# A change to a kernel

A Trainium2 kernel in raw Bass. Each change is traced through the code before it is run; then its result is given, and at the end why.

## The inputs

From the reference program:

~~~python
kernel_name = 'mk_macaron_d1_jaxref_r8_fdc018'
_drawn_inputs = setup_inputs
def setup_inputs(seed: int=0):
    np.random.seed(seed)
    _w = jnp.asarray
    def _L0_attn_setup():
        import jax, jax.numpy as jnp
        import numpy as np
        D_MODEL = 256
        N_HEADS = 16
        HEAD_DIM = D_MODEL // N_HEADS
        key = jax.random.key(seed)
        ks = jax.random.split(key, 5)
        b, l, d = (2, 256, D_MODEL)
        x = jax.random.normal(ks[0], (b, l, d), dtype=jnp.float32)
        s_qkv = 1.0 / np.sqrt(d)
        W_qkv = jax.random.uniform(ks[1], (3 * d, d), dtype=jnp.float32, minval=-s_qkv, maxval=s_qkv)
        b_qkv = jax.random.uniform(ks[2], (3 * d,), dtype=jnp.float32, minval=-s_qkv, maxval=s_qkv)
        W_out = jax.random.uniform(ks[3], (d, d), dtype=jnp.float32, minval=-s_qkv, maxval=s_qkv)
        b_out = jax.random.uniform(ks[4], (d,), dtype=jnp.float32, minval=-s_qkv, maxval=s_qkv)
        return {'x': x, 'W_qkv': W_qkv, 'b_qkv': b_qkv, 'W_out': W_out, 'b_out': b_out}
    _L0_attn_in = _L0_attn_setup()
    def _L0_ffn_setup():
        import jax, jax.numpy as jnp
        import numpy as np
        HIDDEN = 256
        N_EXPERTS = 8
        N_SHARED = 2
        TOP_K = 2
        MOE_FF = 176
        SHARED_FF = N_SHARED * MOE_FF
        SCALE = 2.5
        BATCH, SEQ = (2, 128)
        key = jax.random.key(seed)
        ks = jax.random.split(key, 8)
        s = 0.02
        return {'hidden_states': jax.random.normal(ks[0], (BATCH, SEQ, HIDDEN), jnp.float32), 'gate_w': jax.random.normal(ks[1], (N_EXPERTS, HIDDEN), jnp.float32) * s, 'shared_wg': jax.random.normal(ks[2], (SHARED_FF, HIDDEN), jnp.float32) * s, 'shared_wu': jax.random.normal(ks[3], (SHARED_FF, HIDDEN), jnp.float32) * s, 'shared_wd': jax.random.normal(ks[4], (HIDDEN, SHARED_FF), jnp.float32) * s, 'exp_wg': jax.random.normal(ks[5], (N_EXPERTS, MOE_FF, HIDDEN), jnp.float32) * s, 'exp_wu': jax.random.normal(ks[6], (N_EXPERTS, MOE_FF, HIDDEN), jnp.float32) * s, 'exp_wd': jax.random.normal(ks[7], (N_EXPERTS, HIDDEN, MOE_FF), jnp.float32) * s}
    _L0_ffn_in = _L0_ffn_setup()
    _d = {'L0_attn_x': _L0_attn_in['x'], 'L0_attn_W_qkv': _L0_attn_in['W_qkv'], 'L0_attn_b_qkv': _L0_attn_in['b_qkv'], 'L0_attn_W_out': _L0_attn_in['W_out'], 'L0_attn_b_out': _L0_attn_in['b_out'], 'L0_ffn_gate_w': _L0_ffn_in['gate_w'], 'L0_ffn_shared_wg': _L0_ffn_in['shared_wg'], 'L0_ffn_shared_wu': _L0_ffn_in['shared_wu'], 'L0_ffn_shared_wd': _L0_ffn_in['shared_wd'], 'L0_ffn_exp_wg': _L0_ffn_in['exp_wg'], 'L0_ffn_exp_wu': _L0_ffn_in['exp_wu'], 'L0_ffn_exp_wd': _L0_ffn_in['exp_wd']}
    _x0 = _d['L0_attn_x']
    _d['L0_attn_x'] = jax.random.normal(jax.random.fold_in(jax.random.key(seed), 1), (4, 1024, 256), dtype=_x0.dtype)
    del _x0
    return _d
def setup_inputs(seed=0):
    import zlib
    import numpy as np
    out = dict(_drawn_inputs(seed))
    spreads = {}
    factors = {'L0_ffn_shared_wg': 2.873,
     'L0_ffn_shared_wu': 2.839,
     'L0_ffn_shared_wd': 2.84,
     'L0_ffn_gate_w': 3.099,
     'L0_ffn_exp_wg': 2.689}
    for name, (base, spread) in spreads.items():
        noise = np.random.default_rng([zlib.crc32(name.encode()), seed]).standard_normal(out[name].shape)
        drawn = base * np.exp(spread * noise) if base else spread * noise
        out[name] = jnp.asarray(drawn.astype(out[name].dtype))
    for name, factor in factors.items():
        out[name] = (out[name] * factor).astype(out[name].dtype)
    return out
~~~

## The kernel

This version passes the check below. Parts that the changes do not touch are left out, as marked.

~~~python
from contextlib import ExitStack
import concourse.bass as bass
from concourse import mybir
ALU = mybir.AluOpType
ACT = mybir.ActivationFunctionType
AX = mybir.AxisListType
F32 = mybir.dt.float32
F32R = mybir.dt.float32r
BF16 = mybir.dt.bfloat16
F16 = mybir.dt.float16
I32 = mybir.dt.int32
U32 = mybir.dt.uint32
ds = bass.ds
P = 128
TOP_K = 2
PARTS = 3
ROUTED_SCALE = 2.5
HALF = 0.5
EPS = 1e-5
def steps(eng, total, unroll):
    for n in range(unroll):
        yield n, n
    with eng.Fori(1, total // unroll - 1) as i:
        for k in range(unroll):
            yield i * unroll + k, k
    for n in range(total - unroll, total):
        yield n, n % unroll
# ... lines 28 to 33 left out
def semaphores(nc, stack, tag):
    made = []
    def clear():
        nc.clear_and_free_semaphores(made)
        nc.all_engine_barrier()
    def sem(name):
        made.append(nc.alloc_semaphore(f"{tag}_{name}"))
        return made[-1]
    stack.callback(clear)
    return sem
class Shapes:
    def __init__(self, x, w_up, w_down, gate):
        self.B, self.L, self.D = x.shape
        self.T = self.B * self.L
        self.NT = self.T // P
        self.NC = self.D // P
        self.NU = w_up.shape[1]
        self.E = gate.shape[1]
        self.NS = self.NU - self.E
        self.FF = w_up.shape[2] // 2
        self.NJ = self.T * TOP_K // P + self.E
# ... lines 55 to 62 left out
        self.G = self.HEADS // 4
        assert self.NS == 2 and self.NC == 2 and P // 2 < self.FA <= P and self.NT % 4 == 0 and self.NJ % 4 == 0
def feed_forward(nc, tag, S, X, ST, MV, ident, w_up, w_down, w_shared, gate, xn_dram, y_dram, out_dram):
    D, NT, NS, FF, E, NJ = S.D, S.NT, S.NS, S.FF, S.E, S.NJ
    with ExitStack() as ctx:
        def sb(name, shape, dt=F32):
            return ctx.enter_context(nc.sbuf_tensor(f"{tag}_{name}", shape, dt))
# ... lines 70 to 72 left out
        RSTD = sb("RSTD", [P, NT])
# ... lines 74 to 76 left out
        with ExitStack() as inner:
            W = inner.enter_context(nc.sbuf_tensor(f"{tag}_W", [P, E, S.BLOCK], F32R))
# ... lines 79 to 84 left out
def front_stage(nc, tag, S, X, ST, MV, ident, w_up, w_down, w_shared, gate, xn_dram,
                W, WU, WS, RSTD, OFF, W12, slots_u, tok_u, unit_i):
    D, NT, NS, FF, E, NJ = S.D, S.NT, S.NS, S.FF, S.E, S.NJ
    FA, FB = S.FA, S.FB
    NG = NT * TOP_K
    NW = NT // 4
# ... lines 91 to 97 left out
    RING = 3
    with ExitStack() as c1:
        sem = semaphores(nc, c1, f"{tag}1")
        def sb(name, shape, dt=F32):
            return c1.enter_context(nc.sbuf_tensor(f"{tag}1_{name}", shape, dt))
        def ps(name, shape):
            return c1.enter_context(nc.psum_tensor(f"{tag}1_{name}", shape, F32))
# ... lines 105 to 107 left out
        XN = sb("XN", [P, 2, 4, D])
# ... lines 109 to 169 left out
        consts = sem("consts")
        chain = sem("chain")
        gate_w = sem("gate_w")
        rstd_in = sem("rstd_in")
        rstd_out = sem("rstd_out")
# ... lines 175 to 200 left out
        def x_part(part, q):
            cols = slice(part * 8 * P, (part + 1) * 8 * P)
# ... lines 203 to 237 left out
        def _(pool):
            nc.gpsimd.iota(prio_i[:, :], pattern=[[-1, E]], base=E, channel_multiplier=0).then_inc(consts, 1)
            nc.gpsimd.iota(row_i[:, :], pattern=[[1, P]], base=0, channel_multiplier=0).then_inc(consts, 1)
            nc.gpsimd.iota(id_i[:, :, :], pattern=[[0, TOP_K], [P, NT]], base=-S.T // 2,
                           channel_multiplier=1).then_inc(consts, 1)
# ... lines 243 to 245 left out
            nc.gpsimd.affine_select(out=lower_t[:, :], in_=ones_b[:, :], compare_op=ALU.is_gt, fill=0.0,
                                    base=0, pattern=[[1, P]], channel_multiplier=-1).then_inc(consts, 1)
# ... lines 248 to 266 left out
            def h_low(w, m):
                pool.wait_ge(hh_done, HC * w + m + 1)
                nc.gpsimd.tensor_tensor(hs[1][:, w, m, :], H[:, (HC * w + m) % 2, :],
                                        hs[0][:, w, m, :].bitcast(F32), ALU.subtract).then_inc(hl_pool, 1)
# ... lines 271 to 282 left out
        def _(act):
            for h in range(2):
                act.wait_ge(rstd_in, h + 1)
                cols = RSTD[:, h * NT // 2:(h + 1) * NT // 2]
# ... lines 287 to 293 left out
            def keep_xn(q):
                act.wait_ge(xn_ready, 4 * q + 4)
                act.dma_start(xn_dram[q * 4 * P:(q + 1) * 4 * P, :].rearrange("(i p) d -> p i d", p=P),
                              XN[:, q % 2, :, :]).then_inc(xn_out[q % 2], 16)
# ... lines 298 to 314 left out
            def h_high(w, m):
                n = HC * w + m
                act.wait_ge(h_ready, n + 1)
                nc.scalar.activation(hs[0][0:CHUNKS[m][1], w, m, :], H[0:CHUNKS[m][1], n % 2, :],
                                     ACT.Copy).then_inc(hh_done, 1)
            def expert_high(n):
# ... lines 321 to 323 left out
                nc.scalar.activation(W[:, e, S.UH:S.UH + 4 * FF], raw[b][:, 0:4 * FF], ACT.Copy).then_inc(expert_hi, 1)
# ... lines 325 to 366 left out
        def _(dve):
            count = [0]
            def link(ins):
                count[0] += 1
                ins.then_inc(chain, 1)
                dve.wait_ge(chain, count[0])
# ... lines 373 to 380 left out
            def aggregate(h):
# ... lines 382 to 384 left out
                nc.vector.tensor_scalar(RSTD[:, h * NT // 2:(h + 1) * NT // 2], MV[:, h * NT // 2:(h + 1) * NT // 2, 1],
                                        EPS, None, ALU.add).then_inc(rstd_in, 1)
            def invert(h):
                dve.wait_ge(rstd_out, h + 1)
                cols = RSTD[:, h * NT // 2:(h + 1) * NT // 2]
                link(nc.vector.reciprocal(cols, cols))
# ... lines 391 to 398 left out
            def x_low(q, j):
                dve.wait_ge(xh_done, 2 * q + j + 1)
                cols = slice(j * 2 * P, (j + 1) * 2 * P)
                nc.vector.tensor_tensor(x_part(1, q)[:, :, cols], ps_x[j][:, :].rearrange("p (c n) -> p c n", c=2),
                                        x_part(0, q)[:, :, cols].bitcast(F32), ALU.subtract).then_inc(xl_done, 1)
# ... lines 404 to 416 left out
            def add_shared(n):
                dve.wait_ge(y_done, n + 1)
                x_t = X[:, 2 * n:2 * n + 2, :]
                nc.vector.scalar_tensor_tensor(x_t, ps_y[n % 2][:, :].rearrange("p (i d) -> p i d", i=2), HALF, x_t,
                                               ALU.mult, ALU.add).then_inc(x_done, 1)
            def constants():
                dve.wait_ge(consts, 6)
# ... lines 424 to 429 left out
                nc.vector.memset(W[FB:2 * FB, :, S.BL:S.BL + D].bitcast(F32), 0.0).then_inc(cleared, 1)
# ... lines 431 to 439 left out
            def choose(k):
# ... lines 441 to 446 left out
                else:
                    nc.vector.tensor_tensor(SEL[:, :, :].rearrange("p e t -> p t e"), OH[:, 0, :, :],
                                            OH[:, 1, :, :], ALU.add).then_inc(sel_done, 1)
# ... lines 450 to 494 left out
            def one_hot(n):
# ... lines 496 to 509 left out
                nc.vector.tensor_tensor(split(TSEL[:, n % 2, CH // 2:CH, :]), split(EQT[:, n % 2, CH // 2:CH, :]),
                                        each(id_h[:, n * CH + CH // 2:(n + 1) * CH, :], NJ), ALU.mult).then_inc(rows, 1)
# ... lines 512 to 554 left out
        def _(pe):
# ... lines 556 to 593 left out
            def down(w):
                pe.wait_ge(hl_pool, 2 * w + 2)
                pe.wait_ge(hl_dve, w + 1)
                plan = split_passes(HC)
                for pair in range(2):
                    if w >= 1:
                        pe.wait_ge(x_done, 2 * w + pair - 1)
                    for i in range(2):
                        at = (2 * pair + i) * P
                        for n, (m, a, b) in enumerate(plan):
                            used = CHUNKS[m][1]
                            last = nc.tensor.matmul(ps_y[pair][:, i * D:(i + 1) * D], hs[a][0:used, w, m, at:at + P],
                                                    WS[b][0:used, m, :], start=n == 0, stop=n == len(plan) - 1)
                    last.then_inc(y_done, 1)
            def counts():
                pe.wait_ge(sel_done, 1)
                pe.wait_ge(consts, 6)
# ... lines 611 to 638 left out
            down(0)
            counts()
            down(1)
            for n in range(8):
                tokens(n)
# ... lines 644 to 650 stand in the diff
            return c2.enter_context(nc.sbuf_tensor(f"{tag}2_{name}", shape, dt))
        def ps(name):
            return [c2.enter_context(nc.psum_tensor(f"{tag}2_{name}{i}", [P, 512], F32)) for i in range(2)]
        sem = semaphores(nc, c2, f"{tag}2")
        XG = sb("XG", [P, 4, D])
        xs = [sb("xh", [P, 2, D], F32R), sb("xl", [P, 2, D], F32R)]
        SG = sb("SG", [P, 2, FF])
        H = sb("H", [P, 2, FF])
# ... lines 659 to 675 left out
        y_out = [sem(f"y_out{i}") for i in range(4)]
        block = c2.enter_context(nc.Block())
        @block.gpsimd
        def _(pool):
            for j in range(NJ):
                if j >= 4:
                    pool.wait_ge(xT_done, j - 3)
                nc.gpsimd.indirect_dma_start(
                    out=XG[:, j % 4, :], out_offset=None, in_=xn_dram[:, :],
                    in_offset=bass.IndirectOffsetOnAxis(ap=tok_u[:, j:j + 1], axis=0)
# ... lines 686 to 696 stand in the diff
                act.wait_ge(y_done, j + 1)
                if since(j, 4):
                    act.wait_ge(y_out[k], 16 * quarter(j, k))
                nc.scalar.activation(YS[:, k, :], ps_y[k % 2][:, 0:D], ACT.Copy).then_inc(y_copied, 1)
# ... lines 701 to 705 left out
            def h_high(j, k):
                act.wait_ge(hT_done, j + 1)
                if since(j, 2):
# ... lines 709 to 715 stand in the diff
                if since(j, 2):
                    act.wait_ge(h_ready, j - 1)
                nc.scalar.activation(SG[:, k % 2, :], ps_u[k % 2][:, 0:FF], ACT.Silu).then_inc(silu_done, 1)
                if since(j, 1):
# ... lines 720 to 728 stand in the diff
                dve.wait_ge(xh_done, j + 1)
                nc.vector.tensor_tensor(xs[1][:, k % 2, :], ps_x[k % 2][:, 0:D],
                                        xs[0][:, k % 2, :].bitcast(F32), ALU.subtract).then_inc(xl_done, 1)
            def h_low(j, k):
                dve.wait_ge(hh_done, j + 1)
                nc.vector.tensor_tensor(hl[:, k % 2, :], ps_h[k % 2][0:FA, 0:P],
                                        hh[0:FA, k % 2, 0:P].bitcast(F32), ALU.subtract).then_inc(hl_done, 1)
                nc.vector.tensor_tensor(hh[FB:2 * FB, k % 2, P:2 * P], ps_h[k % 2][0:FB, P:2 * P],
                                        hh[0:FB, k % 2, P:2 * P].bitcast(F32), ALU.subtract).then_inc(hl_done, 1)
# ... lines 738 to 744 stand in the diff
                if since(j, 2):
                    dve.wait_ge(hT_done, j - 1)
                nc.vector.tensor_tensor(H[:, k % 2, :], SG[:, k % 2, :], ps_u[k % 2][:, FF:2 * FF],
# ... lines 748 to 759 stand in the diff
                return bass.RuntimeValue.of_register_unchecked(offsets[j], min_val=0, max_val=(E - 1) * S.BLOCK)
            def transpose_x(j, k):
                pe.wait_ge(gathered[k], 16 * (j // 4 + 1))
                for c in range(2):
                    last = nc.tensor.transpose(ps_x[k % 2][:, c * P:(c + 1) * P], XG[:, k, c * P:(c + 1) * P],
                                               ident[:, :])
                last.then_inc(xT_done, 1)
            def up(j, k):
# ... lines 768 to 770 left out
                for i, (c, a, b) in enumerate(plan):
                    last = nc.tensor.matmul(ps_u[k % 2][:, 0:2 * FF], xs[a][:, k % 2, c * P:(c + 1) * P],
                                            W_at[:, ds(offset + ((S.UL if b else S.UH) + c * 2 * FF), 2 * FF)],
                                            start=i == 0, stop=i == len(plan) - 1)
                last.then_inc(up_done, 1)
            def transpose_h(j, k):
                pe.wait_ge(h_ready, j + 1)
                nc.tensor.transpose(ps_h[k % 2][0:FA, 0:P], H[:, k % 2, 0:FA], ident[:, :])
                nc.tensor.transpose(ps_h[k % 2][0:FB, P:2 * P], H[:, k % 2, FA:FF], ident[:, :]).then_inc(hT_done, 1)
            def down(j, k):
                offset = offset_of(j)
                pe.wait_ge(hl_done, 2 * j + 2)
                if since(j, 2):
                    pe.wait_ge(y_copied, j - 1)
                b = k % 2
                plan = ((hh[0:FA, b, 0:P], S.AH), (hh[0:FA, b, 0:P], S.AL), (hl[:, b, :], S.AH),
                        (hh[:, b, P:2 * P], S.BH), (hh[:, b, P:2 * P], S.BL))
                for i, (h, at) in enumerate(plan):
                    last = nc.tensor.matmul(ps_y[b][:, 0:D], h, W_at[0:h.shape[0], ds(offset + at, D)],
                                            start=i == 0, stop=i == len(plan) - 1)
                last.then_inc(y_done, 1)
# ... lines 792 to 794 left out
            for j in range(NJ):
                if j + 1 < NJ:
                    transpose_x(j + 1, (j + 1) % 4)
                up(j, j % 4)
                if j % U == 4 and j + U < NJ:
                    load_offsets(j // U + 1)
                if j >= 1:
# ... lines 802 to 810 stand in the diff
    D, NT, NS, FF = S.D, S.NT, S.NS, S.FF
    HF = NS * FF
# ... lines 813 to 815 left out
    NW = (NT - T0) // 4
    RING = 4
    assert HC == 3 and NW * 5 <= NT
    with ExitStack() as c3:
        sem = semaphores(nc, c3, f"{tag}3")
        def sb(name, shape, dt=F32):
            return c3.enter_context(nc.sbuf_tensor(f"{tag}3_{name}", shape, dt))
        def ps(name, n):
            return [c3.enter_context(nc.psum_tensor(f"{tag}3_{name}{i}", [P, 512], F32)) for i in range(n)]
        YG = sb("YG", [P, RING, TOP_K, D])
        XN = sb("XN", [P, 4 * NW, D])
# ... lines 827 to 830 left out
        gathered = [sem(f"gathered{i}") for i in range(RING)]
# ... lines 832 to 845 left out
        block = c3.enter_context(nc.Block())
        @block.gpsimd
        def _(pool):
            for t in range(NT):
                if t >= RING:
# ... lines 851 to 857 stand in the diff
        def _(sp):
            if out_dram is not None:
                for t in range(NT):
# ... lines 861 to 863 left out
                    sp.dma_start(out_dram[t * P:(t + 1) * P, :], X[:, t, :]).then_inc(stored, 16)
                sp.wait_ge(stored, 16 * NT)
        @block.scalar
        def _(act):
            def normalise(w):
                for i in range(4 * w, 4 * w + 4):
                    t = T0 + i
                    nc.scalar.activation(XN[:, i, :], X[:, t, :], ACT.Identity, scale=RSTD[:, t:t + 1],
# ... lines 872 to 885 left out
            def h_high(w, m):
                n = HC * w + m
                act.wait_ge(h_ready, n + 1)
                if w >= 2:
                    act.wait_ge(y_done, 2 * w - 2)
                nc.scalar.activation(hs[0][0:CHUNKS[m][1], w % 2, m, :], H[0:CHUNKS[m][1], n % 2, :],
                                     ACT.Copy).then_inc(hh_done, 1)
# ... lines 893 to 908 left out
        def _(dve):
            def x_low(w, j):
                dve.wait_ge(xh_done, 2 * w + j + 1)
                cols = slice(j * 2 * P, (j + 1) * 2 * P)
                nc.vector.tensor_tensor(xs[1][:, w % 2, :, cols], ps_x[j][:, :].rearrange("p (c n) -> p c n", c=2),
                                        xs[0][:, w % 2, :, cols].bitcast(F32), ALU.subtract).then_inc(xl_done, 1)
# ... lines 915 to 921 left out
            def h_low(w, m):
                n = HC * w + m
                used = CHUNKS[m][1]
                dve.wait_ge(hh_done, n + 1)
                nc.vector.tensor_tensor(hs[1][0:used, w % 2, m, :], H[0:used, n % 2, :], hs[0][0:used, w % 2, m, :].bitcast(F32),
                                        ALU.subtract).then_inc(hl_done, 1)
            routed_so_far, shared_so_far, counted = [0], [0], [0]
            def add_shared(w):
                for pair in range(2):
# ... lines 931 to 936 left out
                    nc.vector.scalar_tensor_tensor(x_t, ps_y[pair][:, :].rearrange("p (i d) -> p i d", i=2), HALF, x_t,
                                                   ALU.mult, ALU.add).then_inc(shared_added, 1)
                shared_so_far[0] = T0 + 4 * (w + 1)
            def add_routed():
                t = routed_so_far[0]
                for c in range(TOP_K):
                    if c == 0:
                        dve.wait_ge(gathered[t % RING], 16 * TOP_K * (t // RING + 1))
# ... lines 945 to 950 left out
                    nc.vector.scalar_tensor_tensor(X[:, t, :], YG[:, t % RING, c, :], W12[:, c, t:t + 1], X[:, t, :],
                                                   ALU.mult, ALU.add).then_inc(added if c else mixed, 1)
# ... lines 953 to 993 left out
        def _(pe):
# ... lines 995 to 1016 left out
            def down(w):
                pe.wait_ge(hl_done, HC * (w + 1))
                plan = split_passes(HC)
                for pair in range(2):
                    if w >= 1:
                        pe.wait_ge(shared_added, 2 * w + pair - 1)
                    for i in range(2):
                        at = (2 * pair + i) * P
                        for n, (m, a, b) in enumerate(plan):
                            used = CHUNKS[m][1]
                            last = nc.tensor.matmul(ps_y[pair][:, i * D:(i + 1) * D], hs[a][0:used, w % 2, m, at:at + P],
                                                    WS[b][0:used, m, :], start=n == 0, stop=n == len(plan) - 1)
                    last.then_inc(y_done, 1)
            transpose_window(0)
            for w in range(NW):
# ... lines 1032 to 1035 left out
                if w >= 1:
                    down(w - 1)
                up(w, 2)
            down(NW - 1)
def attention(nc, S, X, ST, MV, ident, w_qkv, b_qk, b_v, w_out, b_out):
    with ExitStack() as ctx:
        V = ctx.enter_context(nc.sbuf_tensor("V", [P, S.NT, S.HEADS, S.HD + 1], F32))
        qk_dram = nc.dram_tensor("qk_scratch", (S.B, S.G, PARTS, P, S.L), BF16, kind="Internal").ap()
        x_dram = nc.dram_tensor("x_scratch", (S.T, S.D), F32, kind="Internal").ap()
        QO = [ctx.enter_context(nc.sbuf_tensor(f"QO{i}", [P, S.HEADS // S.G, S.L], BF16)) for i in range(4)]
# ... lines 1046 to 1058 stand in the diff
    operand, src, at = (QO, q, 0) if n % 2 == 0 else (KO, kk, GF)
# ... lines 1060 to 1066 stand in the diff
    assert G == 4
    NW = S.T // W
    with ExitStack() as c:
        def sb(name, shape, dt=F32):
            return c.enter_context(nc.sbuf_tensor(f"p_{name}", shape, dt))
        def ps(name, n=2):
            return [c.enter_context(nc.psum_tensor(f"p_{name}{i}", [P, 512], F32)) for i in range(n)]
        sem = semaphores(nc, c, "p")
        WR = sb("WR", [P, 2, 3 * D])
        Wh = sb("Wh", [P, 2, 3 * D], F32R)
        Wl = sb("Wl", [P, 2, 3 * D], F32R)
        BQK = sb("BQK", [P, G])
# ... lines 1079 to 1089 stand in the diff
        V2 = V[:, :, :, :].rearrange("p t h e -> p (t h e)")
        weights_in = sem("weights_in")
# ... lines 1092 to 1097 stand in the diff
        xn_ready = sem("xn_ready")
        xT_done = sem("xT_done")
        xh_done = sem("xh_done")
# ... lines 1101 to 1107 left out
        early_in = sem("early_in")
        out_in = sem("out_in")
# ... lines 1110 to 1116 stand in the diff
        @block.sync
        def _(sp):
            sp.dma_start(WR[:, :, :], w_qkv.rearrange("(c p) f -> p c f", p=P)).then_inc(weights_in, 16)
            sp.dma_start(BQK[:, :], b_qk).then_inc(weights_in, 16)
            sp.dma_start(BV[:, :], b_v.rearrange("(a f) -> a f", a=1)
                         .to_broadcast([P, D])).then_inc(weights_in, 16)
            sp.dma_start(x_dram.rearrange("(t p) d -> p t d", p=P), X[:, :, :]).then_inc(x_out, 16)
            sp.dma_start(WOR[:, :, :], w_out.rearrange("(c p) f -> p c f", p=P)).then_inc(out_in, 16)
            sp.dma_start(BO[:, :], b_out.rearrange("(a f) -> a f", a=1).to_broadcast([P, D])).then_inc(out_in, 16)
            sp.wait_ge(ones, 2)
            for k in range(4):
                sp.dma_start(KO[k][len(PAIRS) * HD:len(PAIRS) * HD + PARTS, :, :], ONE[:, :]).then_inc(filled, 16)
            loads = [(g, n) for g in range(EARLY) for n in range(2 * len(PAIRS))]
            for n in range(NW * G):
                w, g = n // G, n % G
                for at, m in loads[n - 8:n - 7] if n >= 8 else ():
                    if m == 0:
                        for k in range(2):
                            sp.wait_ge(qk_out[k][at], 16)
                    load_operand(sp, S, QO, KO, qk_dram, at, m, early_in)
                cols = slice(w % 2 * W, (w % 2 + 1) * W)
                sp.wait_ge(part3_done, n + 1)
# ... lines 1139 to 1150 stand in the diff
            nc.gpsimd.memset(ONE[:, :], 1.0).then_inc(ones, 1)
# ... lines 1152 to 1157 stand in the diff
                    pool.wait_ge(out_hi, 1)
                    nc.gpsimd.tensor_tensor(WO[1][:, :, :], WOR[:, :, :], WO[0][:, :, :].bitcast(F32),
                                            ALU.subtract).then_inc(out_lo, 1)
                parts = QK[:, n // G % 2, n % G, :, :]
                nc.gpsimd.tensor_tensor(parts[:, 2, :], REST[:, n % 2, :], parts[:, 1, :],
# ... lines 1163 to 1170 stand in the diff
            def x_high(w, k, i):
                act.wait_ge(xT_done, 4 * w + i + 1)
# ... lines 1173 to 1177 left out
            def part_2(n, k, g):
                act.wait_ge(rest_done, n + 1)
                nc.scalar.activation(QK[:, k, g, 1, :], REST[:, g % 2, :], ACT.Copy).then_inc(part2_done, 1)
            for i in range(4):
                x_high(0, 0, i)
            for w, k in steps(act, NW, 2):
                if isinstance(w, int) and w == 1:
                    act.wait_ge(out_in, 32)
                    nc.scalar.activation(WO[0][:, :, :], WOR[:, :, :], ACT.Copy).then_inc(out_hi, 1)
                for g in range(G):
                    if until(w, 1, NW):
                        x_high(w + 1, 1 - k, g)
                    act.wait_ge(qk_done, G * w + g + 1)
                    if since(w, 2):
                        act.wait_ge(qk_out[k][g], 16 * half(w, k))
                    nc.scalar.activation(QK[:, k, g, 0, :], ps_qk[g % 2][:, :], ACT.Identity,
                                         bias=BQK[:, g:g + 1]).then_inc(part1_done, 1)
                    if g >= 1 or since(w, 1):
                        part_2(G * w + g - 1, k if g >= 1 else 1 - k, (g - 1) % G)
            part_2(G * NW - 1, 1, G - 1)
        @block.vector
        def _(dve):
            count = [0]
            def link(ins):
# ... lines 1202 to 1215 stand in the diff
                t = 4 * w + i
                nc.vector.tensor_scalar(XN[:, i, :], X2[:, ds(t * D, D)], MV2[:, ds(2 * t, 1)],
                                        RSTD[:, ds(t, 1)], ALU.subtract, ALU.mult).then_inc(xn_ready, 1)
            def x_low(w, k, i):
                dve.wait_ge(xh_done, 4 * w + i + 1)
                nc.vector.tensor_tensor(xs[1][:, k, :, i * P:(i + 1) * P],
                                        ps_x[i % 2][:, 0:D].rearrange("p (c n) -> p c n", c=2),
                                        xs[0][:, k, :, i * P:(i + 1) * P].bitcast(F32),
# ... lines 1224 to 1229 stand in the diff
            for i in range(4):
                x_low(0, 0, i)
            normalise(1, 0)
            for w, k in steps(dve, NW, 2):
                for g in range(G):
                    if g + 1 < G and until(w, 1, NW):
                        normalise(w + 1, g + 1)
                    if g + 1 == G and until(w, 2, NW):
# ... lines 1238 to 1240 left out
                    dve.wait_ge(part1_done, G * w + g + 1)
                    if g >= 2 or since(w, 1):
                        dve.wait_ge(part3_done, G * w + g - 1)
                    nc.vector.scalar_tensor_tensor(REST[:, g % 2, :], ps_qk[g % 2][:, :], BQK[:, g:g + 1],
                                                   QK[:, k, g, 0, :], ALU.add, ALU.subtract).then_inc(rest_done, 1)
                    t = 4 * w + g
                    dve.wait_ge(v_done, t + 1)
                    nc.vector.tensor_tensor(
# ... lines 1249 to 1251 left out
                        BV[:, :].rearrange("p (h e) -> p h e", h=HEADS), ALU.add).then_inc(v_copied, 1)
        @block.tensor
        def _(pe):
            Ws = (Wh, Wl)
            def transpose_x(w, i):
# ... lines 1257 to 1259 left out
                for c in range(2):
                    last = nc.tensor.transpose(ps_x[i % 2][:, c * P:(c + 1) * P],
                                               XN[:, i, c * P:(c + 1) * P], ident[:, :])
# ... lines 1263 to 1266 left out
            for w, k in steps(pe, NW, 2):
                pe.wait_ge(xl_done, 4 * w + 4)
                for g in range(G):
                    if until(w, 1, NW):
                        transpose_x(w + 1, g)
                    if g >= 2 or since(w, 1):
                        pe.wait_ge(rest_done, G * w + g - 1)
# ... lines 1274 to 1278 left out
                        pe.wait_ge(v_copied, 4 * w + g - 1)
                    for i, (c, a, b) in enumerate(split_passes(2)):
# ... lines 1281 to 1287 stand in the diff
    W = 512
    GH = HEADS // G
    GF = D // G
    V1 = HD + 1
    R = len(PAIRS) * HD
# ... lines 1293 to 1299 stand in the diff
    Q = P // 4
    NBLK = W // Q
# ... lines 1302 to 1351 left out
    RING = 3
    SLOTS = 6
    LOAD = 2 * len(PAIRS) * 16
    PLACE = PARTS * 16
    assert GH == 4 and D // G == 64 and GH * NB % RING == 0 and NB * 2 % SLOTS == 0 and NB == 2 * len(PAIRS)
    assert not a_order and not v_order and NU == NA + 3 and sum(map(sum, A_AFTER)) == NA
    with ExitStack() as c:
        def sb(name, shape, dt=F32):
            return c.enter_context(nc.sbuf_tensor(f"s_{name}", shape, dt))
        def ps(name, shape):
            return c.enter_context(nc.psum_tensor(f"s_{name}", shape, F32))
        sem = semaphores(nc, c, "s")
# ... lines 1364 to 1366 left out
        PR = sb("PR", [P, SLOTS, 2, W])
        MX = sb("MX", [P, 2, 2, NBLK])
        NM = sb("NM", [P, 2 * NBLK])
        NMT = sb("NMT", [P, Q])
        NMR = sb("NMR", [P, Q])
# ... lines 1372 to 1386 stand in the diff
        values = sem("values")
        operands = ring("operands", 4)
# ... lines 1389 to 1404 left out
        block = c.enter_context(nc.Block())
# ... lines 1406 to 1408 left out
        def _(sp):
            def place_max(g):
                k = g % 4
                for r, ready in enumerate((max1_done, max2_done, max3_done)):
                    sp.wait_ge(ready, g + 1)
                    sp.dma_start(QO[k][R + r:R + r + 1, :, :], NMS[:, r, :]).then_inc(max_rows[k], 16)
# ... lines 1415 to 1420 stand in the diff
                    if g + 3 < NG:
                        if NB * g + n > 0:
                            sp.wait_ge(pv_done, NB * g + n)
                        load_operand(sp, S, QO, KO, qk_dram, g + 3, n, operands[(g + 3) % 4])
                    if g == NG - 3 and n == 0:
                        sp.dma_start(X0[:, :, :], x_dram[0:FIRST_ROWS * P, :].rearrange("(t p) d -> p t d", p=P)
                                     ).then_inc(rows_in, 16)
                    if n == MAX_N and g + 1 < NG:
# ... lines 1429 to 1439 stand in the diff
                    pool.wait_ge(max_rows[(g - 1) % 4], PLACE * ((g - 1) // 4 + 1))
                nc.gpsimd.tensor_copy(NMS[:, 0, :], NMT[:, :]).then_inc(max1_done, 1)
# ... lines 1442 to 1447 left out
            def prepare(g):
                if g >= 4:
                    pool.wait_ge(pv_done, NB * (g - 3))
                batch = V2[:, ds(g // G * NQ, NQ), g % G * GH * V1:(g % G + 1) * GH * V1]
# ... lines 1452 to 1455 left out
            for g in range(NG):
                k = g % 4
                for n in range(NB):
                    if n in DIAGONAL:
                        for pair in range(2):
# ... lines 1461 to 1463 left out
                            nc.gpsimd.affine_select(out=tile, in_=tile, compare_op=ALU.is_ge, fill=0.0, base=0,
                                                    pattern=[[0, 2], [1, P]], channel_multiplier=-1)\
# ... lines 1466 to 1468 left out
                    if n == 3 and g == NG - 2:
                        pool.wait_ge(rows_in, 16)
                        nc.gpsimd.tensor_tensor(X0[:, :, :], X0[:, :, :],
                                                BO[:, :].unsqueeze(1).to_broadcast([P, FIRST_ROWS, D]),
                                                ALU.add).then_inc(biased, 1)
# ... lines 1474 to 1498 left out
        def _(dve):
# ... lines 1500 to 1502 left out
            def a_unit(g, k, v):
# ... lines 1504 to 1509 left out
                nc.vector.tensor_reduce(MX[:, src, s:s + halves, m],
                                        ps_a[slot][:, 0:halves * keys].rearrange("p (s n) -> p s n", s=halves),
                                        AX.X, ALU.max).then_inc(slot_read, 1)
# ... lines 1513 to 1523 left out
            def normalise(g, k, hf):
                turned = ps_a[out_slot(g, k, hf)[1]][:, :].rearrange("p (j h r) -> p j h r", j=4, h=GH)
                dve.wait_ge(oT_done, 2 * g + hf + 1)
                nc.vector.reciprocal(RC[:, hf, :, :], turned[:, :, :, HD]).then_inc(recip, 1)
# ... lines 1528 to 1554 left out
        def _(pe):
            def a_unit(g, k, v):
# ... lines 1557 to 1559 left out
                if v == 0 and since(g, EARLY):
                    pe.wait_ge(operands[k], LOAD * (quarter(g, k) + (k >= EARLY)))
# ... lines 1562 to 1584 left out
            def b_unit(g, k, n, h):
# ... lines 1586 to 1590 left out
                if u >= RING or since(g, 1):
                    pe.wait_ge(exp_done, GH * NB * g + u + 1 - RING)
                for strip in STRIPS:
                    last = nc.tensor.matmul(ps_b[u % RING][strip, lo:W],
                                            KO[k][0:RM, h, i * P + strip.start:i * P + strip.stop],
                                            QO[k][0:RM, h, hf * W + lo:(hf + 1) * W], start=True, stop=True)
                last.then_inc(b_done, 1)
            def v_step(g, k, n):
                hf, i = B_STEPS[n]
                lo = max(0, i * P - hf * W)
# ... lines 1601 to 1607 left out
                for h in range(GH):
                    last = nc.tensor.matmul(ps_o[32 * h:32 * h + V1, lo:W], VG[k][:, i, h * V1:(h + 1) * V1],
                                            PR[:, (2 * n + h // 2) % SLOTS, h % 2, 0:W - lo],
                                            start=i == 0, stop=i == 4 * hf + 3, skip_group_check=True)
                last.then_inc(pv_done, 1)
            def turn_output(g, k, hf):
                q, slot = out_slot(g, k, hf)
                pe.wait_ge(o_copied, 2 * g + hf + 1)
                pe.wait_ge(slot_read, q + 1 - SLOTS_A)
# ... lines 1617 to 1623 stand in the diff
            turn_max(0, 0)
            for v in range(AHEAD):
# ... lines 1626 to 1644 left out
def output_stage(nc, S, X, ST, ident, WO, BO, X0, x_dram):
    D, NT = S.D, S.NT
    NP = NT // 2
    with ExitStack() as c:
        def sb(name, shape, dt=F32):
            return c.enter_context(nc.sbuf_tensor(f"o_{name}", shape, dt))
        def ps(name):
            return [c.enter_context(nc.psum_tensor(f"o_{name}{i}", [P, 512], F32)) for i in range(4)]
        sem = semaphores(nc, c, "o")
# ... lines 1654 to 1660 left out
        NW = (NT - FIRST_ROWS) // 4
# ... lines 1662 to 1677 left out
        def _(pool):
            for w in range(NW):
                pool.wait_ge(x_in[w], 16)
                tiles = XI[:, 4 * w:4 * w + 4, :]
                nc.gpsimd.tensor_tensor(tiles, tiles, BO[:, :].unsqueeze(1).to_broadcast([P, 4, D]),
                                        ALU.add).then_inc(biased, 1)
# ... lines 1684 to 1704 left out
        def _(dve):
# ... lines 1706 to 1713 left out
            for p in range(NP):
# ... lines 1715 to 1724 left out
                nc.vector.tensor_tensor(X[:, 2 * p:2 * p + 2, :], ps_y[k][:, :].rearrange("p (i d) -> p i d", i=2),
                                        rows, ALU.add).then_inc(x_done, 1)
# ... lines 1727 to 1752 left out
def macaron(nc, x, w_up, w_down, w_shared, gate, w_qkv, b_qk, b_v, w_out, b_out, out):
    S = Shapes(x, w_up, w_down, gate)
    x_rows = x.rearrange("b l d -> (b l) d")
    out_rows = out.rearrange("b l d -> (b l) d")
    with ExitStack() as ctx:
        xn_dram = nc.dram_tensor("xn_scratch", (S.T, S.D), F32, kind="Internal").ap()
        y_dram = nc.dram_tensor("y_scratch", (S.NJ * P, S.D), F32, kind="Internal").ap()
        X = ctx.enter_context(nc.sbuf_tensor("X", [P, S.NT, S.D], F32))
        ST = ctx.enter_context(nc.sbuf_tensor("ST", [P, S.NT, 6], F32))
        MV = ctx.enter_context(nc.sbuf_tensor("MV", [P, S.NT, 2], F32))
        ident = ctx.enter_context(nc.sbuf_tensor("ident", [P, P], F32))
# ... lines 1764 to 1768 left out
        ident_done = nc.alloc_semaphore("ident_done")
        with nc.Block() as block:
            @block.sync
            def _(sp):
                for n in range(4):
                    sp.dma_start(X[:, tiles(n), :], x_tiles[:, tiles(n), :]).then_inc(x_in[n], 16)
# ... lines 1775 to 1783 left out
            def _(pool):
                nc.gpsimd.memset(ident[:, :], 0.0).then_inc(ident_done, 1)
                pool.wait_ge(ident_done, 1)
                nc.gpsimd.affine_select(out=ident[:, :], in_=ident[:, :], compare_op=ALU.not_equal, fill=1.0,
                                        base=0, pattern=[[-1, P]], channel_multiplier=1).then_inc(ident_done, 1)
# ... lines 1789 to 1825 left out
~~~

## The check

Each version is built for the chip and then run in the instruction-level simulator with its race detector on. The run must end, and the outputs must be finite and agree with the reference within bounds. A version can fail by a data race, a semaphore race, a deadlock, NaN or inf, wrong values, a read of memory that it has not written, or a refusal by the build. The simulator fills memory that was never written with NaN and refuses most reads of bytes that still belong to an earlier tile.

## Change 1, to the kernel above

~~~diff
--- before.py
+++ after.py
@@ -644,7 +644,7 @@
 def split_passes(n_chunks):
     return [(c, a, b) for c in range(n_chunks) for a, b in ((0, 0), (0, 1), (1, 0))]
 def expert_stage(nc, tag, S, ident, W, tok_u, unit_i, xn_dram, y_dram):
-    D, FF, E, NJ = S.D, S.FF, S.E, S.NJ
+    D, FF, E, NJ = S.D, S.FF, S.E, S.NJ - 1
     FA, FB = S.FA, S.FB
     with ExitStack() as c2:
         def sb(name, shape, dt=F32):
@@ -686,11 +686,11 @@
                 ).then_inc(gathered[j % 4], 16)
         @block.sync
         def _(sp):
-            for j, k in steps(sp, NJ, 4):
+            for j, k in [(j, j % 4) for j in range(NJ)]:
                 sp.wait_ge(y_copied, j + 1)
                 sp.dma_start(y_dram[ds(j * P, P), :], YS[:, k, :]).then_inc(y_out[k], 16)
             for k in range(4):
-                sp.wait_ge(y_out[k], 16 * (NJ // 4))
+                sp.wait_ge(y_out[k], 16 * len(range(k, NJ, 4)))
         @block.scalar
         def _(act):
             def y_copy(j, k):
@@ -709,7 +709,7 @@
                     act.wait_ge(y_done, j - 1)
                 nc.scalar.activation(hh[0:FA, k % 2, :], ps_h[k % 2][0:FA, 0:2 * P], ACT.Copy).then_inc(hh_done, 1)
             x_high(0, 0)
-            for j, k in steps(act, NJ, 4):
+            for j, k in [(j, j % 4) for j in range(NJ)]:
                 if until(j, 1, NJ):
                     x_high(j + 1, (k + 1) % 4)
                 act.wait_ge(up_done, j + 1)
@@ -720,9 +720,9 @@
                     h_high(j - 1, (k - 1) % 4)
                 if since(j, 2):
                     y_copy(j - 2, (k - 2) % 4)
-            h_high(NJ - 1, 3)
-            y_copy(NJ - 2, 2)
-            y_copy(NJ - 1, 3)
+            h_high(NJ - 1, (NJ - 1) % 4)
+            y_copy(NJ - 2, (NJ - 2) % 4)
+            y_copy(NJ - 1, (NJ - 1) % 4)
         @block.vector
         def _(dve):
             def x_low(j, k):
@@ -738,7 +738,7 @@
             for k in range(2):
                 nc.vector.memset(ps_h[k][:, :], 0.0).then_inc(cleared, 1)
             x_low(0, 0)
-            for j, k in steps(dve, NJ, 4):
+            for j, k in [(j, j % 4) for j in range(NJ)]:
                 if until(j, 1, NJ):
                     x_low(j + 1, (k + 1) % 4)
                 dve.wait_ge(silu_done, j + 1)
@@ -748,12 +748,12 @@
                                         ALU.mult).then_inc(h_ready, 1)
                 if since(j, 1):
                     h_low(j - 1, (k - 1) % 4)
-            h_low(NJ - 1, 3)
+            h_low(NJ - 1, (NJ - 1) % 4)
         @block.tensor
         def _(pe):
             W_at = W[:, :, :].rearrange("p e f -> p (e f)")
             U = 12
-            offsets = [pe.alloc_register(f"{tag}_offset{j}") for j in range(NJ)]
+            offsets = [pe.alloc_register(f"{tag}_offset{j}") for j in range(S.NJ)]
             def load_offsets(s):
                 pe.load(offsets[s * U:(s + 1) * U], unit_i[0:1, s * U:(s + 1) * U])
             def offset_of(j):
@@ -802,9 +802,9 @@
                     transpose_h(j - 1, (j - 1) % 4)
                 if j >= 2:
                     down(j - 2, (j - 2) % 4)
-            transpose_h(NJ - 1, 3)
-            down(NJ - 2, 2)
-            down(NJ - 1, 3)
+            transpose_h(NJ - 1, (NJ - 1) % 4)
+            down(NJ - 2, (NJ - 2) % 4)
+            down(NJ - 1, (NJ - 1) % 4)
 def quarter(n, k):
     return n // 4 if isinstance(n, int) else (n - k) // 4
 def combine_stage(nc, tag, S, X, ST, ident, WU, WS, RSTD, OFF, W12, slots_u, y_dram, out_dram):
@@ -851,7 +851,7 @@
                     pool.wait_ge(added, t - RING + 1)
                 for c in range(TOP_K):
                     nc.gpsimd.indirect_dma_start(
-                        out=YG[:, t % RING, c, :], out_offset=None, in_=y_dram[:, :],
+                        out=YG[:, t % RING, c, :], out_offset=None, in_=y_dram[0:(S.NJ - 1) * P, :],
                         in_offset=bass.IndirectOffsetOnAxis(ap=slots_u[:, c, t:t + 1], axis=0)
                     ).then_inc(gathered[t % RING], 16)
         @block.sync
@@ -1046,13 +1046,21 @@
         KO = [ctx.enter_context(nc.sbuf_tensor(f"KO{i}", [P, S.HEADS // S.G, S.L], BF16)) for i in range(4)]
         WO = [ctx.enter_context(nc.sbuf_tensor(f"WO{n}", [P, 2, S.D], F32R)) for n in ("h", "l")]
         BO = ctx.enter_context(nc.sbuf_tensor("BO", [P, S.D], F32))
-        project_stage(nc, S, X, ST, MV, ident, w_qkv, b_qk, b_v, w_out, b_out, V, QO, KO, WO, BO, qk_dram, x_dram)
+        identb = ctx.enter_context(nc.sbuf_tensor("identb", [P, P], BF16))
+        neg = ctx.enter_context(nc.sbuf_tensor("neg", [P, 2, P], BF16))
         X0 = ctx.enter_context(nc.sbuf_tensor("X0", [P, FIRST_ROWS, S.D], F32))
-        softmax_stage(nc, S, ident, V, X, QO, KO, BO, X0, qk_dram, x_dram)
+        with ExitStack() as stores:
+            QK = stores.enter_context(nc.sbuf_tensor("QK", [P, 2, S.G, PARTS, 4 * P], BF16))
+            sem = semaphores(nc, stores, "qk")
+            qk_out = [[sem(f"out{k}{g}") for g in range(S.G)] for k in range(2)]
+            project_stage(nc, S, X, ST, MV, ident, w_qkv, b_qk, b_v, w_out, b_out, V, QO, KO, WO, BO, identb, neg,
+                          X0, QK, qk_out, qk_dram, x_dram)
+            softmax_stage(nc, S, ident, identb, neg, V, X, QO, KO, BO, X0, QK, qk_out, qk_dram, x_dram)
         output_stage(nc, S, X, ST, ident, WO, BO, X0, x_dram)
 PAIRS = ((0, 0), (0, 1), (1, 0), (1, 1), (0, 2), (2, 0))
 EARLY = 2
 FIRST_ROWS = 8
+NEG = -1e30
 def load_operand(eng, S, QO, KO, qk_dram, g, n, done):
     HD, GF = S.HD, S.D // S.G
     part, (q, kk) = n // 2, PAIRS[n // 2]
@@ -1060,7 +1068,8 @@
     eng.dma_start(operand[g % 4][part * HD:(part + 1) * HD, :, :].rearrange("e (h c) l -> e h c l", h=2),
                   qk_dram[g // S.G, g % S.G, src, at:at + GF, :]
                   .rearrange("(h e c) l -> e h c l", h=2, c=2)).then_inc(done, 16)
-def project_stage(nc, S, X, ST, MV, ident, w_qkv, b_qk, b_v, w_out, b_out, V, QO, KO, WO, BO, qk_dram, x_dram):
+def project_stage(nc, S, X, ST, MV, ident, w_qkv, b_qk, b_v, w_out, b_out, V, QO, KO, WO, BO, identb, neg,
+                  X0, QK, qk_out, qk_dram, x_dram):
     D, NT, HD, HEADS, G, L = S.D, S.NT, S.HD, S.HEADS, S.G, S.L
     GF = D // G
     W = 4 * P
@@ -1079,11 +1088,11 @@
         WOR = sb("WOR", [P, 2, D])
         BV = sb("BV", [P, D])
         RSTD = sb("RSTD", [P, NT])
-        XN = sb("XN", [P, 4, D])
+        XN = X0[:, 0:4, :]
         xs = [sb("xh", [P, 2, 2, W], F32R), sb("xl", [P, 2, 2, W], F32R)]
-        QK = sb("QK", [P, 2, G, PARTS, W], BF16)
         ONE = sb("ONE", [len(PAIRS) * HD, P], BF16)
         REST = sb("REST", [P, 2, W])
+        zero_b = sb("zero_b", [P, 2, P], BF16)
         ps_x, ps_qk, ps_v = ps("ps_x"), ps("ps_qk"), ps("ps_v")
         X2 = X[:, :, :].rearrange("p t d -> p (t d)")
         MV2 = MV[:, :, :].rearrange("p t s -> p (t s)")
@@ -1092,6 +1101,7 @@
         weights_hi = sem("weights_hi")
         weights = sem("weights")
         ones = sem("ones")
+        consts = sem("consts")
         chain = sem("chain")
         rstd_in = sem("rstd_in")
         rstd_out = sem("rstd_out")
@@ -1110,7 +1120,6 @@
         out_hi = sem("out_hi")
         out_lo = sem("out_lo")
         filled = sem("filled")
-        qk_out = [[sem(f"qk_out{k}{g}") for g in range(G)] for k in range(2)]
         v_done = sem("v_done")
         v_copied = sem("v_copied")
         block = c.enter_context(nc.Block())
@@ -1139,12 +1148,13 @@
                 sp.dma_start(qk_dram[w // 2, g, :, :, cols].rearrange("t p l -> p t l"),
                              QK[:, w % 2, g, :, :]).then_inc(qk_out[w % 2][g], 16)
             for k in range(2):
-                for g in range(G):
-                    sp.wait_ge(qk_out[k][g], 16 * (NW // 2))
+                for g in range(EARLY, 3):
+                    sp.wait_ge(qk_out[k][g], 16)
             sp.wait_ge(x_out, 16)
             sp.wait_ge(early_in, 16 * len(loads))
             sp.wait_ge(filled, 16 * 4)
             sp.wait_ge(out_in, 32)
+            sp.wait_ge(consts, 3)
         @block.gpsimd
         def _(pool):
             nc.gpsimd.memset(V[:, :, :, HD:HD + 1], 1.0).then_inc(ones, 1)
@@ -1152,6 +1162,11 @@
             pool.wait_ge(weights_hi, 1)
             nc.gpsimd.tensor_tensor(Wl[:, 1, :], WR[:, 1, :], Wh[:, 1, :].bitcast(F32),
                                     ALU.subtract).then_inc(weights, 1)
+            nc.gpsimd.memset(zero_b[:, :, :], 0.0).then_inc(consts, 1)
+            pool.wait_ge(consts, 1)
+            nc.gpsimd.affine_select(out=neg[:, :, :], in_=zero_b[:, :, :], compare_op=ALU.is_ge, fill=NEG, base=0,
+                                    pattern=[[0, 2], [-1, P]], channel_multiplier=1).then_inc(consts, 1)
+            nc.gpsimd.tensor_copy(identb[:, :], ident[:, :]).then_inc(consts, 1)
             for n in range(NW * G):
                 pool.wait_ge(part2_done, n + 1)
                 if n == 6:
@@ -1163,8 +1178,10 @@
                                         ALU.subtract).then_inc(part3_done, 1)
         @block.scalar
         def _(act):
-            act.wait_ge(rstd_in, 1)
-            nc.scalar.activation(RSTD[:, :], RSTD[:, :], ACT.Sqrt).then_inc(rstd_out, 1)
+            for h in range(2):
+                act.wait_ge(rstd_in, h + 1)
+                cols = RSTD[:, h * NT // 2:(h + 1) * NT // 2]
+                nc.scalar.activation(cols, cols, ACT.Sqrt).then_inc(rstd_out, 1)
             act.wait_ge(weights_in, 48)
             for c in (1, 0):
                 nc.scalar.activation(Wh[:, c, :], WR[:, c, :], ACT.Copy).then_inc(weights_hi, 1)
@@ -1202,14 +1219,17 @@
                 count[0] += 1
                 ins.then_inc(chain, 1)
                 dve.wait_ge(chain, count[0])
-            for t in range(NT):
-                last = nc.vector.bn_aggr(MV[:, t, :], ST[:, t, :])
-            link(last)
-            nc.vector.tensor_scalar(RSTD[:, :], MV[:, :, 1], EPS, None, ALU.add).then_inc(rstd_in, 1)
-            dve.wait_ge(rstd_out, 1)
-            link(nc.vector.reciprocal(RSTD[:, :], RSTD[:, :]))
-            dve.wait_ge(weights_in, 48)
-            dve.wait_ge(ones, 1)
+            def invert(h):
+                dve.wait_ge(rstd_out, h + 1)
+                cols = RSTD[:, h * NT // 2:(h + 1) * NT // 2]
+                link(nc.vector.reciprocal(cols, cols))
+            for h in range(2):
+                for t in range(h * NT // 2, (h + 1) * NT // 2):
+                    last = nc.vector.bn_aggr(MV[:, t, :], ST[:, t, :])
+                link(last)
+                nc.vector.tensor_scalar(RSTD[:, h * NT // 2:(h + 1) * NT // 2], MV[:, h * NT // 2:(h + 1) * NT // 2, 1],
+                                        EPS, None, ALU.add).then_inc(rstd_in, 1)
+            invert(0)
             def normalise(w, i):
                 if since(w, 1):
                     dve.wait_ge(xT_done, 4 * w + i - 3)
@@ -1224,6 +1244,9 @@
                                         ALU.subtract).then_inc(xl_done, 1)
             for i in range(4):
                 normalise(0, i)
+            invert(1)
+            dve.wait_ge(weights_in, 48)
+            dve.wait_ge(ones, 1)
             dve.wait_ge(weights_hi, 2)
             nc.vector.tensor_tensor(Wl[:, 0, :], WR[:, 0, :], Wh[:, 0, :].bitcast(F32),
                                     ALU.subtract).then_inc(weights, 1)
@@ -1281,7 +1304,7 @@
                         last = nc.tensor.matmul(ps_v[g % 2][:, 0:D], xs[a][:, k, c, g * P:(g + 1) * P],
                                                 Ws[b][:, c, 2 * D:3 * D], start=i == 0, stop=i == 5)
                     last.then_inc(v_done, 1)
-def softmax_stage(nc, S, ident, V, ATT, QO, KO, BO, X0, qk_dram, x_dram):
+def softmax_stage(nc, S, ident, identb, neg, V, ATT, QO, KO, BO, X0, QK, qk_out, qk_dram, x_dram):
     D, NT, HD, HEADS, G, L = S.D, S.NT, S.HD, S.HEADS, S.G, S.L
     NG = S.B * G
     NQ = L // P
@@ -1293,7 +1316,6 @@
     RM = R + PARTS
     STRIPS = [slice(j * P // 4, (j + 1) * P // 4) for j in range(4)]
     SCALE = float(HD) ** -0.5
-    NEG = -1e30
     B_STEPS = [(hf, i) for hf in range(2) for i in range(4 * hf + 4)]
     NB = len(B_STEPS)
     DIAGONAL = [n for n, (hf, i) in enumerate(B_STEPS) if i >= 4 * hf]
@@ -1372,15 +1394,11 @@
         NMS = sb("NMS", [P, PARTS, Q], BF16)
         OS = sb("OS", [P, W])
         RC = sb("RC", [P, 2, 4, GH])
-        identb = sb("identb", [P, P], BF16)
-        zero_b = sb("zero_b", [P, 2, P], BF16)
-        neg = sb("neg", [P, 2, P], BF16)
         ps_a = [ps(f"ps_a{i}", [P, W]) for i in range(SLOTS_A)]
         ps_b = [ps(f"ps_b{i}", [P, W]) for i in range(RING)]
         ps_o = ps("ps_o", [P, W])
         ATT2 = ATT[:, :, :].rearrange("p t d -> p (t d)")
         V2 = V[:, :, :, :].rearrange("p t h e -> p t (h e)")
-        consts = sem("consts")
         presets = sem("presets")
         rows_in = sem("rows_in")
         biased = sem("biased")
@@ -1415,6 +1433,9 @@
             for g in range(EARLY, 3):
                 for n in range(NB):
                     load_operand(sp, S, QO, KO, qk_dram, g, n, operands[g])
+            for k in range(2):
+                for g in range(G):
+                    sp.wait_ge(qk_out[k][g], 16 * (S.T // (8 * P)))
             place_max(0)
             for g in range(NG):
                 for n in range(NB):
@@ -1429,11 +1450,6 @@
                         place_max(g + 1)
         @block.gpsimd
         def _(pool):
-            nc.gpsimd.memset(zero_b[:, :, :], 0.0).then_inc(consts, 1)
-            pool.wait_ge(consts, 1)
-            nc.gpsimd.affine_select(out=neg[:, :, :], in_=zero_b[:, :, :], compare_op=ALU.is_ge, fill=NEG, base=0,
-                                    pattern=[[0, 2], [-1, P]], channel_multiplier=1).then_inc(consts, 1)
-            nc.gpsimd.tensor_copy(identb[:, :], ident[:, :]).then_inc(consts, 1)
             def split_max(g):
                 pool.wait_ge(slot_read, max_slot(g, g % 4)[0] + 1)
                 if g >= 1:
@@ -1617,7 +1633,6 @@
                 for j in range(4):
                     last = nc.tensor.transpose(ps_a[slot][:, j * P:(j + 1) * P], OS[:, j * P:(j + 1) * P], ident[:, :])
                 last.then_inc(oT_done, 1)
-            pe.wait_ge(consts, 3)
             pe.wait_ge(presets, 1)
             for v in range(NA):
                 a_unit(0, 0, v)
~~~

### Trace

**Step 1. The diff, in order.**
- `expert_stage`: local `NJ` becomes `S.NJ - 1`. The sync, scalar and vector loops go from `steps` to Python lists. Tail slots become `(NJ - 1) % 4` and similar; final `y_out` waits become `16 * len(range(k, NJ, 4))`. The register list keeps `S.NJ`.
- `combine_stage`: the gather source shrinks to `y_dram[0:(S.NJ - 1) * P, :]`.
- `attention`: `identb`, `neg`, `X0` are allocated before `project_stage`. `QK` and eight `qk_out` semaphores live across both stages.
- `project_stage`: `XN` becomes a view of `X0`; `zero_b` and `consts` arrive; final `qk_out` waits shrink to g=2; RSTD is made in two halves.
- `softmax_stage`: loses `identb`, `zero_b`, `neg`, `consts` and their pe wait; sync gains full `qk_out` waits.

**Step 2. Are 71 blocks enough?** T = 4096, so `S.NJ` = 8192/128 + 8 = 72. Eight experts padded to 128 use at most (8192 + 8·127)/128 = 71.9 blocks, hence 71. Largest slot is 9087, inside 71·128 = 9088 rows. The slot arithmetic is left out, but padding per expert to 128 never needs block 71.

**Step 3. Offsets.** `load_offsets(j // U + 1)` fires at j%12 == 4 with j+12 < 71. At j=52, 64 < 71 loads segment 5, registers 60..71; the list has 72. At j=64, 76 < 71 is false. Block 70 has its register.

**Step 4. Expert tails.** Last j is 70, slot 2. Scalar ends with `h_high(70, 2)`, `y_copy(69, 1)`, `y_copy(70, 2)`; pe ends with `transpose_h(70, 2)`, `down(69, 1)`, `down(70, 2)`. Parities match. In a middle trip j=35, k=3: `16 * quarter(35, 3)` = 128, the eight earlier stores of slot 3. Final waits are 18, 18, 18, 17 stores, sum 71. `ds(j * P, P)` with an integer was already used in the prologue of `steps`. Counts close.

**Step 5. RSTD halves.** Vector runs both aggregates, each closed by `link(last)`, and increments `rstd_in` to 1 and 2. Scalar does Sqrt per half. `invert(0)` waits `rstd_out` 1 and covers t=0..15; `normalise(0, i)` needs t=0..3. `invert(1)` waits 2 and precedes `normalise(1, 0)`, so t=16 in window 4 is ready. `link` puts a semaphore wait after the reciprocal, which the DRAIN warning requires. The waits on `weights_in` and `ones` are moved, and still precede the `Wl` work and V adds. No cycle: scalar's two waits depend on vector work issued before any wait on scalar.

**Step 6. Constants.** Pool memsets `zero_b`, waits `consts` 1, then `affine_select` into `neg` and a copy into `identb`, total 3. Sync waits 3 before its block ends, which covers the removed `pe.wait_ge(consts, 3)`. All operands are SBUF, legal for GpSimd.

**Step 7. `qk_out`.** NW = 4096/512 = 8, four stores per (k, g). The block ends with stores possibly in flight, but `QK` and semaphores survive. Can the wait of 16 for g=2 be met by mixed increments? Window 2's store follows scalar's `act.wait_ge(qk_out[k][g], 16 * half(w, k))`, hence window 0's has fully landed. Softmax loads g=2 (batch 0, windows 0 and 1), then waits 16·(4096/1024) = 64 = 4 stores before any load of g ≥ 3. DRAM ordering holds.

**Step 8. `XN` on `X0`.** Projection writes and reads rows 0..3 of `X0`; the `rows_in` DMA comes in softmax, after the stage. The view keeps shape [P, 4, D]. No overlap in time.

**Step 9. Does projection still fit?** Growth is 8192 (`X0`) + 256 + 512 + 512 − 4096 = 5376 bytes per partition. Stage live set in bytes:
- `X` 32·256·4 = 32768; `ST` 768; `MV` 256; `ident` 512: 34304.
- `V` 32·16·17·4 = 34816: 69120.
- `QO`, `KO`: 8 · (4·1024·2) = 65536: 134656.
- `WO` 2·2048 = 4096, `BO` 1024: 139776.
- `identb` 256, `neg` 512, `X0` 8192: 148736.
- `QK` 2·4·3·512·2 = 24576: 173312.
- `WR`, `Wh`, `Wl` 3·6144 = 18432: 191744.
- `BQK` 16, `WOR` 2048, `BV` 1024, `RSTD` 128: 194960.
- `xs` 2·8192 = 16384: 211344.
- `ONE` 256, `REST` 4096, `zero_b` 512: 216208.

The Trainium skill's SBUF page gives 224 KiB less 16 KiB of descriptor scratch, about 208 KiB = 212992. The total is 3216 bytes over. The earlier version summed to 216208 − 5376 = 210832, which fits with 2160 spare; so the earlier pass agrees with the count. Lines 1764–1768 are left out and could only add.

**Step 10. Is any counted buffer freed earlier?** `X`, `V`, `QO`, `KO`, `WO`, `BO` enter stacks open through the stage. The feed-forward's tensors sit in its own stack and are not counted. The alias has saved only 4096 of the 8192 that `X0` brings in. Nothing printed frees 3216 bytes.

**Step 11. Softmax space.** 173312 + `PR` 6·2·512·4 = 24576 + about 3 KiB of small tensors is near 200900. `VG` is left out; as float32 it is 4·2176 = 8704, near 209600, within the limit.

**Step 12. Weighing.** Ordering, counts and values trace clean in every hunk. The space of `project_stage` exceeds the usable partition by 3216 bytes, met at build on every schedule. The remaining doubt is the allocator's exact limit. The forecast is a build refusal for lack of SBUF.

Verdict before the run: the build refuses it (chance of passing: 17 in 100).

### Result

The version was refused by the build.

~~~text
AssertionError: ran out of SBUF while allocating tensor p_REST (dt.float32[128, 2, 512]); need 4096B, have 1216B (base=228128, top=229344)
  line 1806, in macaron: attention(nc, S, X, ST, MV, ident, w_qkv, b_qk, b_v, w_out, b_out)
  line 1056, in attention: project_stage(nc, S, X, ST, MV, ident, w_qkv, b_qk, b_v, w_out, b_out, V, QO, KO, WO, BO, identb, neg,
  line 1094, in project_stage: REST = sb("REST", [P, 2, W])
  line 1080, in sb: return c.enter_context(nc.sbuf_tensor(f"p_{name}", shape, dt))
~~~

## Trying a fix

Step 9 found it. The message stops at `p_REST`: need 4096B, have 1216B, with the 512 bytes of `zero_b` still to come, so 3392 are missing. `X0` rows 4 to 7 idle during projection and have exactly the bytes of `REST`; a view there keeps the early allocation.

~~~diff
--- before.py
+++ after.py
@@ -1092,5 +1092,5 @@
         xs = [sb("xh", [P, 2, 2, W], F32R), sb("xl", [P, 2, 2, W], F32R)]
         ONE = sb("ONE", [len(PAIRS) * HD, P], BF16)
-        REST = sb("REST", [P, 2, W])
+        REST = X0[:, 4:8, :].rearrange("p (k i) d -> p k (i d)", k=2)
         zero_b = sb("zero_b", [P, 2, P], BF16)
         ps_x, ps_qk, ps_v = ps("ps_x"), ps("ps_qk"), ps("ps_v")
~~~

`REST` keeps shape [P, 2, 512], disjoint from `XN` in rows 0 to 3. After it `zero_b` takes 512 of the 1216 bytes, leaving 704. The `rows_in` DMA overwrites `X0` only in the next stage, after the block has ended. The softmax stage now also holds `QK`; with `VG` likely 8704 bytes it comes near 209750 of 212960. Its left-out allocations and the ordering of stores across stages remain the risks, both small. Chance of passing: 86 in 100.

The patched version passed the check.

The run confirms that the space now suffices in both stages and that the forecast's two risks did not come about; the patched version was not run on a chip. The patch cures the fault for the check, adds no wait and keeps each part of the change. It gives up only separate storage for `REST`. The forecast's figure for the softmax stage guessed the dtype of `VG`, and said "likely"; the pass fits it without proving it.

## Why change 1 failed

The rule is the allocator's per-partition SBUF limit, shown by the message and close to the figure on the Trainium skill's SBUF page: tensors whose lifetimes overlap must fit together. Before the change, `X0` was allocated after `project_stage`, and `identb`, `zero_b` and `neg` belonged to `softmax_stage`. `QK` only moves outwards and was already counted in the projection.

On a chip. The build refuses this version, so no program exists and nothing reaches a chip.

The trace in hindsight. The forecast was right. Step 9 decided it by adding the live tensors of `project_stage`, with the 16 KiB scratch subtracted. Two of its numbers are off. "The total is 3216 bytes over" (repeated in steps 10 and 12): by the message it is 3392, from 144 uncounted bytes and a top 32 bytes below 224 KiB. "fits with 2160 spare": by the same count it was 1984. Its growth figure of 5376 holds. The result settles step 12's doubt about the allocator's limit. Step 2 rested on left-out slot arithmetic, step 7 partly on the unseen `half`, and step 11 guessed the dtype of `VG`; the patched version keeps those parts and passed the simulator.

To carry over. When a change lengthens a tensor's lifetime across another stage, add up that stage's live bytes per partition, including the descriptor scratch, and subtract only what an alias really replaces: here a 4096-byte `XN` against an 8192-byte `X0`.
